# A change to a kernel

A Trainium2 kernel in raw Bass. Each change is traced through the code before it is run; then its result is given, and at the end why.

## The inputs

From the reference program:

~~~python
kernel_name = 'mk_conv_attn_hybrid_d2_conv_nhwc128_8b78d5'
~~~

The reference program's inputs, by name, type and shape:

~~~text
x: float32 [4, 32, 128, 128]
L0_conv_key_w: float32 [1, 16, 16, 9, 2]
L0_conv_key_skip_w: float32 [1, 16]
L0_conv_key_skip_b: float32 [16]
L0_conv_query_w: float32 [1, 16, 16, 9, 2]
L0_conv_query_skip_w: float32 [1, 16]
L0_conv_query_skip_b: float32 [16]
L0_conv_value_w: float32 [1, 16, 16, 9, 2]
L0_conv_value_skip_w: float32 [1, 16]
L0_conv_value_skip_b: float32 [16]
L0_conv_proj_w: float32 [16, 1, 32, 17, 2]
L0_conv_proj_skip_w: float32 [16, 1]
L0_conv_proj_skip_b: float32 [1]
L0_conv_norm1_g: float32 [1]
L0_conv_norm1_b: float32 [1]
L0_conv_attn_norm_g: float32 [1]
L0_conv_attn_norm_b: float32 [1]
L0_conv_norm2_g: float32 [1]
L0_conv_norm2_b: float32 [1]
L0_conv_mixer_w1: float32 [1, 1, 32, 17, 2]
L0_conv_mixer_skip_w1: float32 [1, 1]
L0_conv_mixer_skip_b1: float32 [1]
L0_conv_mixer_norm_g1: float32 [1]
L0_conv_mixer_norm_b1: float32 [1]
L0_conv_mixer_w2: float32 [1, 1, 32, 17, 2]
L0_conv_mixer_skip_w2: float32 [1, 1]
L0_conv_mixer_skip_b2: float32 [1]
L0_conv_mixer_norm_g2: float32 [1]
L0_conv_mixer_norm_b2: float32 [1]
L0_conv_mixer_out_g: float32 [1]
L0_conv_mixer_out_b: float32 [1]
L1_attn_rotation_params: float32 [16384]
L1_attn_entangle_params: float32 [16384]
L1_attn_Wq: float32 [128, 128]
L1_attn_Wk: float32 [128, 128]
L1_attn_Wv: float32 [128, 128]
L1_ffn_router_w: float32 [128, 8]
L1_ffn_router_b: float32 [8]
L1_ffn_expert_w: float32 [8, 128, 128]
L1_ffn_expert_b: float32 [8, 128]
~~~

## The kernel

This version passes the check below. Parts that the changes do not touch are left out, as marked.

~~~python
from contextlib import ExitStack
import numpy as np
# ... lines 3 to 8 stand in the diff
P = 128
NB, NT, NH, NW = 4, 32, 128, 128
NI = NB * NT
HEADS = 16
K33 = 33
FQ = 2 * K33
K17 = 17
FM = 2 * K17
ROWS = 2 * K17
NM = ROWS * K17
# ... lines 19 to 21 left out
GRP = 4
NG = NI // GRP
# ... lines 24 to 26 left out
D = 128
SEQ = NT * NH
KT = SEQ // P
QC = 512
NQC = SEQ // QC
# ... lines 32 to 37 left out
def tables():
# ... lines 39 to 48 left out
    low = np.zeros((ROWS, K17))
# ... lines 50 to 52 left out
    low[0, 0] = 1
# ... lines 54 to 64 left out
    at, where = 0, {}
# ... lines 66 to 74 left out
class Chain:
    def __init__(self, eng, sem):
        self.eng, self.sem, self.n, self.off = eng, sem, 0, 0
    def step(self, ins):
        ins.then_inc(self.sem, 1)
        self.n += 1
        self.eng.wait_ge(self.sem, self.off + self.n)
    def enter(self, it, per):
        self.before, self.per = self.n, per
# ... lines 84 to 87 left out
        self.off = 0
def reached(eng, sem, value):
    if not (isinstance(value, int) and value <= 0):
        eng.wait_ge(sem, value)
def over(ap, axis, n):
    shape = list(ap.shape)
    return ap.unsqueeze(axis).to_broadcast(shape[:axis] + [n] + shape[axis:])
def semaphores(nc, held, stage, names):
    made = {n: nc.alloc_semaphore(f"{stage}_{n}") for n in names.split()}
    held.extend(made.values())
# ... lines 98 to 105 stand in the diff
    m.keep = keep
    m.ident = keep[:, 0:P]
    m.tie = keep[:, P:].rearrange("p (i j) -> p i j", i=EXPERTS)
    small = sb(ctx, "small", [P, 208])
    m.sc = small[:, 0:len(SCALARS)]
    m.skips = small[:, 32:96]
    m.biases = small[:, 96:144]
    m.col = small[:, 144:176]
    m.gram = small[:, 176:208]
    m.ps = [ctx.enter_context(nc.psum_tensor(f"bank{i}", [P, 512], F32)) for i in range(8)]
    with ExitStack() as l0:
        c0 = where['dft'][0]
        m.tab = sb(l0, "table", [P, where['var'][1] - c0])
        def tab(name, rows=P):
            lo, hi = where[name]
            return m.tab[0:rows, lo - c0:hi - c0]
        m.dft = tab('dft')
        m.dft17 = m.dft.rearrange("p (s k) -> p s k", s=2)[:, :, 0:K17]
        m.rows, m.cols, m.batch, m.low, m.var = tab('rows', FM), tab('cols', FM), tab('batch'), tab('low'), tab('var')
        pair = sb(l0, "pair", [P, 2, 2 * NM])
        m.wraw = pair[0:64, 0, :].rearrange("p (r k c) -> p r k c", r=ROWS, c=2)
        m.weff = pair[0:64, 1, :].rearrange("p (c m) -> p c m", c=2)
        m.feat = pair[:, 0, :].rearrange("p (x y) -> p x y", x=FM)
# ... lines 129 to 140 left out
        m.turned = r[:, :]
# ... lines 142 to 156 left out
    m.mixD = b[:, 2048:2176]
    m.mixT = b[:, 2176:2304]
    m.mixA = b[:, 2304:2432]
    m.score, m.expo, m.prob = (b[:, 10496 + 512 * i:11008 + 512 * i].rearrange("p (h s) -> p h s", h=HEADS)
                               for i in range(3))
    m.dcq = b[0:1, 12804:13316].rearrange("p (h s) -> p h s", h=HEADS)
    m.dck = b[0:1, 13316:15364].rearrange("p (h t) -> p h t", h=HEADS)
    m.wk = b[:, 15364:16384]
    m.zprod = b[:, 0:4096].rearrange("p (s k h t) -> p s k h t", s=2, k=4, h=4)
# ... lines 166 to 181 stand in the diff
        m.lnT = sb(l2, "normed_T", [P, 2, GRP, P])
        m.rw = sb(l2, "router_weights", [P, EXPERTS])
        m.rb = sb(l2, "router_biases", [P, EXPERTS])
        m.eb = sb(l2, "expert_biases", [EXPERTS, D])
        m.gT = sb(l2, "gates_T", [EXPERTS, 2, GRP, P])
        m.pa = sb(l2, "scaled_a", [P, 2, 4, D])
        m.pb = sb(l2, "scaled_b", [P, 2, 4, D])
        m.pc = sb(l2, "scaled_sum", [P, 2, 4, D])
        m.y = sb(l2, "group_result", [P, 2, GRP, D])
# ... lines 191 to 193 left out
        m.fac = sb(l2, "row_factors", [P, 4, NI])
    return m
def stage_tokens(nc, held, m, ins, tok, const):
    s = semaphores(nc, held, "tokens", "tables x weights cleared scalars v sums averaged added rooted stored ready")
    x = ins['x'].rearrange("b t h w -> (b t) h w")
    Q = NH // 4
    nt = m.keep.shape[1]
    with nc.Block() as block:
        @block.sync
        def _(sp):
            for q in range(4):
                sp.dma_start(m.a[:, q * Q:q * Q + Q, :], x[:, q * Q:q * Q + Q, :]).then_inc(s.x, 16)
            sp.wait_ge(s.ready, 1)
            for q in range(4):
                sp.dma_start(tok[:, q * Q:q * Q + Q, :], m.a[:, q * Q:q * Q + Q, :]).then_inc(s.stored, 16)
            sp.wait_ge(s.stored, 64)
        @block.gpsimd
        def _(pool):
            pool.memset(m.wraw, 0.0).then_inc(s.cleared, 1)
            pool.memset(m.mixw, 0.0).then_inc(s.cleared, 1)
            pool.memset(m.turned, 0.0)
        @block.scalar
        def _(act):
# ... lines 217 to 219 left out
            with nc.allow_non_contiguous_dma(reason="skip weights and biases, a few numbers"):
                for i, n in enumerate(SCALARS):
                    src = ins[n]
                    if len(src.shape) == 2:
                        src = src.rearrange("a b -> (a b)")
                    act.dma_start(m.sc[:, i:i + 1], src.partition_broadcast(P)).then_inc(s.scalars, 16)
                for i, n in enumerate(['query', 'key', 'value', 'proj']):
                    w = ins[f'L0_conv_{n}_skip_w'].rearrange("a b -> (a b)")
                    act.dma_start(m.skips[:, 16 * i:16 * i + 16], w.partition_broadcast(P)).then_inc(s.scalars, 16)
                    if n == 'proj':
                        w = ins['L0_conv_proj_w'][:, 0]
                        act.dma_start(m.wraw[48:64, 0:16], w[:, 0:16]).then_inc(s.weights, 16)
                        act.dma_start(m.wraw[48:64, K17 + 1:ROWS], w[:, 31:15:-1]).then_inc(s.weights, 16)
# ... lines 233 to 236 left out
                    act.dma_start(m.wraw[16 * i:16 * i + 16, 0:8, 0:9], w[:, 0:8]).then_inc(s.weights, 16)
                    act.dma_start(m.wraw[16 * i:16 * i + 16, K17 + 1:K17 + 9, 0:9], w[:, 15:7:-1])\
                        .then_inc(s.weights, 16)
                load_mixer(act, m, ins, 1, s.weights)
            act.wait_ge(s.added, 1)
            act.activation(m.spare[:, 320:352], m.spare[:, 320:352], ACT.Sqrt).then_inc(s.rooted, 1)
            act.wait_ge(s.added, 2)
            act.activation(m.col[:, 4:5], m.col[:, 3:4], ACT.Sqrt).then_inc(s.rooted, 1)
            act.wait_ge(s.tables, 32)
            act.wait_ge(s.weights, 16 * 10)
            act.wait_ge(s.scalars, 16 * (len(SCALARS) + 7))
        @block.tensor
        def _(pe):
            pe.wait_ge(s.tables, 32)
            pe.wait_ge(s.sums, 1)
            pe.matmul(m.ps[0][:, 0:32], m.batch, m.spare[:, 192:224], start=True, stop=True).then_inc(s.averaged, 1)
            pe.wait_ge(s.sums, 2)
            pe.matmul(m.ps[1][:, 0:32], m.batch, m.spare[:, 352:384], start=True, stop=True).then_inc(s.averaged, 1)
        @block.vector
        def _(vec):
# ... lines 257 to 260 left out
            sq = m.spare[:, 448:512].rearrange("p (g k) -> p g k", g=32)
# ... lines 262 to 277 left out
            vec.tensor_scalar(rstd, m.ps[1][:, 0:32], EPS, None, ALU.add).then_inc(s.added, 1)
            vec.wait_ge(s.rooted, 1)
# ... lines 280 to 291 left out
            vec.tensor_scalar(m.col[:, 3:4], m.col[:, 3:4], EPS, None, ALU.add).then_inc(s.added, 1)
            vec.wait_ge(s.rooted, 2)
# ... lines 294 to 298 left out
def load_mixer(eng, m, ins, i, sem):
    w = ins[f'L0_conv_mixer_w{i}'][0, 0]
    eng.dma_start(m.mixw[:, 0:16], w[0:16].partition_broadcast(P)).then_inc(sem, 16)
    eng.dma_start(m.mixw[:, K17 + 1:ROWS], w[31:15:-1].partition_broadcast(P)).then_inc(sem, 16)
def stage_forward(nc, held, m, tok):
    s = semaphores(nc, held, "forward", "in0 in1 in2 in3 first copied second scaled v")
# ... lines 305 to 308 left out
    with nc.Block() as block:
        @block.sync
        def _(sp):
            def body(it):
                for u in range(UN):
                    g = it * UN + u
                    reached(sp, s.first, g - UN + 1)
                    sp.dma_start(m.load[:, u], tok_img[:, bass.ds(g * GRP, GRP), :]).then_inc(arrived[u], 16)
            body(0)
            with sp.Fori(1, NG // UN) as it:
                body(it)
# ... lines 320 to 341 left out
        def _(act):
            with act.Fori(0, NG // UN) as it:
                for u in range(UN):
                    g = it * UN + u
                    act.wait_ge(s.first, g + 1)
                    act.copy(m.half33[:, bass.ds(g * GRP, GRP), :],
                             m.ps[u % 2][:, 0:GRP * FQ].rearrange("p (t x) -> p t x", t=GRP)).then_inc(s.copied, 1)
        @block.vector
        def _(vec):
            c = Chain(vec, s.v)
            for r in range(rounds):
                vec.wait_ge(s.second, r + 1)
                vec.tensor_scalar(m.ft[:, r * per:r * per + per, :].rearrange("p x y -> p (x y)"),
                                  m.ps[4 + r % 4][:, 0:per * FQ], m.col[:, 0:1], None, ALU.mult)\
                    .then_inc(s.scaled, 1)
            vec.wait_ge(s.scaled, rounds)
            c.step(vec.tensor_scalar(m.ft[:, 0, 0:1], m.ft[:, 0, 0:1], m.col[:, 1:2], None, ALU.add))
# ... lines 359 to 365 left out
    c.step(vec.scalar_tensor_tensor(out=im[:, 0:K17], in0=sc, scalar=-1.0, in1=cs, op0=ALU.mult, op1=ALU.subtract))
def stage_modes(nc, held, m):
    s = semaphores(nc, held, "modes", "v modes weights high turned copied gram")
    R2 = 2.0 ** 0.5
    wt = m.weff.rearrange("p c (r k) -> p c r k", r=ROWS)
# ... lines 371 to 458 left out
def stage_weights(nc, held, m):
    s = semaphores(nc, held, "weights", "v")
    w = weight_views(m)
    with nc.Block() as block:
        @block.vector
        def _(vec):
# ... lines 465 to 471 left out
            low = over(m.low, 2, HEADS)
# ... lines 473 to 511 left out
    w.ar, w.ai, w.an, w.ur, w.ui, w.t1, w.t2, w.t3, w.t4 = big
    w.cg, w.cm = m.wk[:, 960:976], m.wk[:, 976:992]
    w.r1, w.mix = m.wk[:, 640:656], m.wk[:, 656:688]
    w.r2, w.r3, w.one = m.wk[:, 720:736], m.wk[:, 800:816], m.wk[:, 880:912]
    return w
def stage_scores(nc, held, m):
    s = semaphores(nc, held, "scores", "v a p0 p1 p2 p3 used done sub exp cleared probs turned copied mixed mixc")
# ... lines 519 to 521 left out
    with nc.Block() as block:
        def operands(k, j):
            a, part = left[j]
# ... lines 525 to 573 left out
        def _(act):
            for k in range(LOWT):
                if k:
                    act.wait_ge(s.used, 4 * (k - 1) + 4)
                a, part = left[3]
# ... lines 579 to 611 left out
def stage_mix(nc, held, m, mix):
# ... lines 613 to 617 left out
    with nc.Block() as block:
# ... lines 619 to 649 left out
        def _(act):
            for k, (m0, n) in enumerate(MT):
                act.wait_ge(s.turned, k + 1)
                src = m.ps[k % 3][:, 0:2 * P].rearrange("p (c n) -> p c n", c=2)[:, :, 0:n]
                act.copy(m.modes[:, :, m0:m0 + n], src).then_inc(s.copied, 1)
            copy_coefficients(act, m, s, len(MT))
        @block.sync
        def _(sp):
            sp.wait_ge(s.added, NCH)
            for q in range(4):
                sp.dma_start(mix[:, 32 * q:32 * q + 32, :], m.a[:, 32 * q:32 * q + 32, :]).then_inc(s.stored, 16)
            sp.wait_ge(s.stored, 64)
        @block.vector
        def _(vec):
# ... lines 664 to 670 left out
            for i, (k, q) in enumerate(steps):
# ... lines 672 to 674 left out
                for j, (part, u) in enumerate([(0, w.ur), (1, w.ui), (0, w.ui), (1, w.ur)]):
                    src = m.ps[2 * (i % 3) + part][0:n, :].rearrange("p (h t) -> p h t", h=4)
                    ins = vec.tensor_tensor(m.zprod[0:n, i % 2, j], src, over(u[0:n, k, 4 * q:4 * q + 4], 2, P), ALU.mult)
# ... lines 678 to 707 left out
    return vec.scalar_tensor_tensor(out=g[:, 0, :, 1], in0=ip, scalar=-1.0, in1=im_, op0=ALU.mult, op1=ALU.subtract)
# ... lines 709 to 734 left out
def banked(m, bank):
    return m.ps[bank][:, :].rearrange("p (t w) -> p t w", t=GRP)
def stage_inverse(nc, held, m, kind, mix=None, ins=None):
# ... lines 738 to 858 left out
    sc1, bi1, sc2, bi2, sa, sb = (m.aff[:, i, :] for i in range(6))
# ... lines 860 to 863 left out
        def _(pe):
            pe.wait_ge(s.ones, 1)
            for i, src in enumerate([total, t]):
                pe.wait_ge(s.sums, i + 1)
                pe.matmul(m.ps[i][:, 0:P], ones, src, start=True, stop=True).then_inc(s.summed, 1)
        @block.scalar
        def _(act):
            for i, (dst, src) in enumerate([(root, var), (root2, t)][:2 if kind == 'proj' else 1]):
                act.wait_ge(s.added, i + 1)
                act.activation(dst, src if i else root, ACT.Sqrt).then_inc(s.rooted, 1)
# ... lines 874 to 906 left out
def stage_attended(nc, held, m):
    s = semaphores(nc, held, "attended", "normed staged first copied")
    with nc.Block() as block:
        @block.vector
        def _(vec):
            def step(t, u):
# ... lines 913 to 919 left out
                if live(g):
                    vec.wait_ge(s.first, g + 1)
                    vec.tensor_copy(m.half17[:, bass.ds(g * GRP, GRP), :],
                                    m.ps[u % 2][:, 0:GRP * FM].rearrange("p (t x) -> p t x", t=GRP))\
                        .then_inc(s.copied, 1)
            sweep(vec, step, 2)
        @block.scalar
        def _(act):
            def step(t, u):
                act.wait_ge(s.normed, t + 1)
                reached(act, s.first, t - 1)
                for j in range(GRP):
                    img = bass.ds(t * GRP + j, 1)
                    e = act.activation(m.ust[:, u % 2, j, :], m.b[:, img, :].rearrange("p a w -> p (a w)"), ACT.Identity,
                                       scale=m.aff[:, 2, img], bias=m.aff[:, 3, img])
                e.then_inc(s.staged, 1)
            sweep(act, step, 0)
        @block.tensor
        def _(pe):
            def step(t, u):
                pe.wait_ge(s.staged, t + 1)
                reached(pe, s.copied, t - 1)
                for j in range(GRP):
                    mm = pe.matmul(m.ps[u % 2][:, j * FM:j * FM + FM], m.ust[:, u % 2, j, :], m.dft17,
                                   start=True, stop=True)
                mm.then_inc(s.first, 1)
            sweep(pe, step, 0)
def stage_mixer(nc, held, m, i):
    s = semaphores(nc, held, f"mixer{i}", "v second added rooted coef turned copied")
# ... lines 949 to 953 left out
    var, root, fac, con = (m.col[:, 16 + j:17 + j] for j in range(4))
    with nc.Block() as block:
        @block.tensor
        def _(pe):
            for r, (lo, hi) in enumerate(rounds):
                for xf in range(lo, hi):
                    mm = pe.matmul(m.ps[r][:, (xf - lo) * FM:(xf - lo) * FM + FM], m.half17[:, :, xf], m.dft17,
                                   start=True, stop=True)
                mm.then_inc(s.second, 1)
            turn_coefficients(pe, m, s, 0)
        @block.scalar
        def _(act):
            act.wait_ge(s.added, 1)
            act.activation(root, var, ACT.Sqrt).then_inc(s.rooted, 1)
            copy_coefficients(act, m, s, 0)
        @block.vector
        def _(vec):
# ... lines 971 to 989 left out
            vec.tensor_scalar(var, var, EPS, None, ALU.add).then_inc(s.added, 1)
            vec.wait_ge(s.rooted, 1)
# ... lines 992 to 996 left out
def stage_residual(nc, held, m, ins):
    s = semaphores(nc, held, "residual", "in0 in1 in2 in3 normed partly whole")
# ... lines 999 to 1001 left out
    with nc.Block() as block:
        @block.sync
        def _(sp):
            def body(it):
                for u in range(UN):
                    g = it * UN + u
                    reached(sp, s.whole, g - UN + 1)
                    sp.dma_start(load[:, u], x_img[:, bass.ds(g * GRP, GRP), :]).then_inc(arrived[u], 16)
# ... lines 1010 to 1013 left out
        def _(act):
            def step(t, u):
                for j in range(GRP):
                    img = bass.ds(t * GRP + j, 1)
                    a = m.a[:, img, :].rearrange("p a w -> p (a w)")
                    e = act.activation(a, a, ACT.Identity, scale=m.aff[:, 0, img], bias=m.aff[:, 1, img])
                e.then_inc(s.normed, 1)
            sweep(act, step, 0)
        @block.gpsimd
        def _(pool):
            def body(it):
                for u in range(UN):
                    g = it * UN + u
                    pool.wait_ge(arrived[u], (it + 1) * 16)
                    pool.tensor_tensor(group(m.b, g), group(m.b, g), load[:, u], ALU.add).then_inc(s.partly, 1)
            with pool.Fori(0, NG // UN) as it:
                body(it)
        @block.vector
        def _(vec):
            def step(t, u):
                if live(t):
                    reached(vec, s.whole, t)
                    vec.wait_ge(s.normed, t + 1)
# ... lines 1037 to 1039 left out
                if live(g):
                    if isinstance(g, int) and g == NG - 1:
                        vec.wait_ge(s.whole, NG)
                    for j in range(GRP):
                        img = bass.ds(g * GRP + j, 1)
                        vec.bn_stats(m.stat[:, img, :], m.b[:, img, :])
            sweep(vec, step, 1)
def row_factors(vec, c, st, fac, factor, rooted):
    mean, dev, t, q = (fac[:, i, :] for i in range(4))
    vec.tensor_tensor(t, st[:, :, 1], st[:, :, 4], ALU.add)
    c.step(vec.tensor_tensor(dev, st[:, :, 1], st[:, :, 4], ALU.subtract))
    vec.tensor_scalar(mean, t, 0.5, None, ALU.mult)
    c.step(vec.tensor_scalar(dev, dev, 0.5, None, ALU.mult))
    c.step(vec.tensor_tensor(dev, dev, dev, ALU.mult))
    c.step(vec.tensor_tensor(q, st[:, :, 2], st[:, :, 5], ALU.add))
    c.step(vec.scalar_tensor_tensor(out=dev, in0=q, scalar=1.0 / D, in1=dev, op0=ALU.mult, op1=ALU.add))
    vec.tensor_scalar(dev, dev, EPS, None, ALU.add).then_inc(factor, 1)
# ... lines 1057 to 1068 stand in the diff
            for i, n in enumerate(names):
                src = ins[n]
                if len(src.shape) == 1:
                    src = src.rearrange("(d e) -> d e", d=D)
                sp.dma_start(raw[:, i, :], src).then_inc(s.loaded, 16)
# ... lines 1074 to 1079 stand in the diff
            pe.wait_ge(s.mapsc, 1)
            for i in (0, 1):
                mm = pe.matmul(m.ps[6][:, i * D:i * D + D], rawT[:, i, :], rawT[:, 2 + i, :], start=True, stop=True)
            mm.then_inc(s.maps, 1)
            def step(t, u):
                pe.wait_ge(s.staged, t + 1)
                reached(pe, s.copied, t - 1)
                for j in range(GRP):
                    mm = pe.transpose(m.ps[u % 2][:, j * P:j * P + P], ln[:, u % 2, j, :], m.ident)
                mm.then_inc(s.turnedr, 1)
            sweep(pe, step, 0)
        @block.scalar
        def _(act):
            act.wait_ge(s.factor, 1)
            act.activation(fac[:, 1], fac[:, 1], ACT.Sqrt).then_inc(s.rooted, 1)
            def step(t, u):
                act.wait_ge(s.turnedr, t + 1)
                act.copy(group(m.a, t), banked(m, u % 2)).then_inc(s.copied, 1)
            sweep(act, step, 0)
        @block.vector
        def _(vec):
            c = Chain(vec, s.v)
# ... lines 1102 to 1107 stand in the diff
            vec.wait_ge(s.maps, 1)
            vec.wait_ge(s.mapsc, 1)
            vec.tensor_copy(m.maps[:, 0:2, :].rearrange("p k d -> p (k d)"), m.ps[6][:, 0:2 * D])
            vec.tensor_copy(m.maps[:, 2, :], rawT[:, 4, :])
            def step(t, u):
                reached(vec, s.turnedr, t - 1)
                for j in range(GRP):
                    img = t * GRP + j
                    e = vec.tensor_scalar(ln[:, u % 2, j, :], m.b[:, bass.ds(img, 1), :], fac[:, 0, bass.ds(img, 1)],
                                          fac[:, 1, bass.ds(img, 1)], ALU.subtract, ALU.mult)
                e.then_inc(s.staged, 1)
# ... lines 1119 to 1266 stand in the diff
    out_img = out.rearrange("b t h w -> h (b t) w")
    ONE = 1
    stored = [s.stored0, s.stored1]
    with nc.Block() as block:
        @block.sync
        def _(sp):
            with nc.allow_non_contiguous_dma(reason="weights of the experts, once"):
                sp.dma_start(m.w8[:, :].rearrange("p (e c) -> p e c", e=EXPERTS),
                             ins['L1_ffn_expert_w'].rearrange("e d c -> d e c")).then_inc(s.loaded, 16)
                sp.dma_start(m.rw[:, :], ins['L1_ffn_router_w']).then_inc(s.loaded, 16)
                sp.dma_start(m.rb[:, :], ins['L1_ffn_router_b'].partition_broadcast(P)).then_inc(s.loaded, 16)
                sp.dma_start(m.eb[:, :], ins['L1_ffn_expert_b']).then_inc(s.loaded, 16)
            with sp.Fori(0, NG // 2) as it:
                for u in (0, 1):
                    g = it * 2 + u
                    sp.wait_ge(s.result, g + 1)
                    sp.dma_start(out_img[:, bass.ds(g * GRP, GRP), :], m.y[:, u]).then_inc(stored[u], 16)
# ... lines 1284 to 1286 left out
        def _(pe):
            pe.wait_ge(s.loaded, 64)
            def experts(g, u, tiles):
                for j in tiles:
# ... lines 1291 to 1296 left out
                    mm.then_inc(s.tiles, 1)
            def step(t, u):
                if live(t):
                    pe.wait_ge(s.normed, t + 1)
# ... lines 1301 to 1303 left out
                    mm.then_inc(s.turned, 1)
# ... lines 1305 to 1312 left out
                if live(t):
                    pe.wait_ge(s.copied, t + 1)
# ... lines 1315 to 1329 left out
        def _(act):
            act.wait_ge(s.factor, 1)
            act.activation(m.fac[:, 1], m.fac[:, 1], ACT.Sqrt).then_inc(s.rooted, 1)
            def scale(g, u, tiles):
                for j in tiles:
                    n = g * GRP + j
                    act.wait_ge(s.tiles, n + 1)
# ... lines 1337 to 1341 left out
            def step(t, u):
                if live(t):
                    act.wait_ge(s.turned, t + 1)
                    reached(act, s.tiles, (t - 1) * GRP)
                    act.copy(m.lnT[:, u % 2], banked(m, 0)).then_inc(s.copied, 1)
# ... lines 1347 to 1349 left out
                if live(t):
                    act.wait_ge(s.shifted, t + 1)
                    act.activation(m.gt[:, u % 2, 1], m.gt[:, u % 2, 1], ACT.Exp).then_inc(s.exp, 1)
# ... lines 1353 to 1360 left out
        def _(pool):
            with pool.Fori(0, NI // 2) as it:
                for u in (0, 1):
                    n = it * 2 + u
                    pool.wait_ge(s.scaled_a, n + 1)
                    pool.wait_ge(s.scaled_b, n + 1)
                    pool.wait_ge(s.reduced, ONE + it * 2)
                    pool.tensor_tensor(m.pc[:, u], m.pa[:, u], m.pb[:, u], ALU.add).then_inc(s.scaled_sum, 1)
        @block.vector
        def _(vec):
            c = Chain(vec, s.v)
            vec.sem_inc(s.reduced, ONE)
            vec.wait_ge(s.loaded, 64)
            row_factors(vec, c, m.st, m.fac, s.factor, s.rooted)
            def normed(t, u):
# ... lines 1376 to 1380 left out
                e.then_inc(s.normed, 1)
            def weigh(g, u, tiles, before):
                for j in tiles:
                    n = g * GRP + j
                    vec.wait_ge(s.tiles, n + 1)
                    reached(vec, s.scaled_sum, n - 1)
                    src = m.ps[4 + 2 * (j % 2)][:, :].rearrange("p (e c) -> p e c", e=4)
# ... lines 1388 to 1449 left out
        held = []
# ... lines 1451 to 1482 left out
def kernel(**inputs):
# ... lines 1484 to 1487 left out
    for name in NAMES:
        a = np.ascontiguousarray(inputs[name])
        arrays[f"in_{name}"] = a
        ins[name] = nc.dram_tensor(f"in_{name}", a.shape, mybir.dt.from_np(a.dtype), kind="ExternalInput").ap()
# ... lines 1492 to 1498 left out
~~~

## The check

Each version is built for the chip and then run in the instruction-level simulator with its race detector on. The run must end, and the outputs must be finite and agree with the reference within bounds. A version can fail by a data race, a semaphore race, a deadlock, NaN or inf, wrong values, a read of memory that it has not written, or a refusal by the build. The simulator fills memory that was never written with NaN and refuses most reads of bytes that still belong to an earlier tile. The race detector takes semaphore waits and drains, with what follows from them, as order. Queue order serves between TensorE's matmuls and transposes, except in the row-tile case below; on another engine it does not order a compute instruction's write after an earlier compute instruction's read, whatever the distance. It also counts as data races, when nothing orders them, two engines on one PSUM bank and 32-partition quadrant, reads included; two matmuls from different row tiles of one tiling mode into one bank and quadrant; and two Pool instructions in which different Q7 cores both read or both write the same 16 partitions, the cores being counted from each operand's start partition. A wait on an engine's compute instruction covers its earlier compute instructions. Most reads of SBUF or PSUM bytes last written under another tensor's name are refused, padding included.

## Change 1, to the kernel above

~~~diff
--- before.py
+++ after.py
@@ -3,6 +3,8 @@
 import concourse.bass as bass
 from concourse import mybir
 F32 = mybir.dt.float32
+F32R = mybir.dt.float32r
+F16 = mybir.dt.float16
 ALU = mybir.AluOpType
 ACT = mybir.ActivationFunctionType
 AX = mybir.AxisListType
@@ -98,8 +100,8 @@
     return Names(made)
 def memory(nc, ctx, where):
     m = Views()
-    def sb(scope, name, shape):
-        return scope.enter_context(nc.sbuf_tensor(name, shape, F32))
+    def sb(scope, name, shape, dtype=F32):
+        return scope.enter_context(nc.sbuf_tensor(name, shape, dtype))
     m.a = sb(ctx, "images_a", [P, NI, NW])
     m.b = sb(ctx, "images_b", [P, NI, NW])
     keep = sb(ctx, "keep", [P, where['tie'][1]])
@@ -166,16 +168,23 @@
     m.zsum = b[:, 4096:8192].rearrange("p (c h t) -> p c h t", c=2, h=HEADS)
     m.st = sb(ctx, "row_stats", [P, NI, 6])
     with ExitStack() as l1:
-        m.kT = sb(l1, "keys_T", [P, SEQ])
-        m.qT = sb(l1, "queries_T", [P, SEQ])
-        m.q2 = sb(l1, "query_norms", [P, SEQ])
-        m.v = sb(l1, "values", [P, KT, D + 1])
+        m.scratch = sb(l1, "normed_scratch", [P, 3072])
+    with ExitStack() as l1:
+        m.kH = sb(l1, "keys_high", [P, SEQ], F32R)
+        m.kL = sb(l1, "keys_low", [P, SEQ], F32R)
+        m.v = sb(l1, "values", [P, KT, 2 * D + 2], F16)
+        m.qH = sb(l1, "queries_high", [P, 2, QC], F32R)
+        m.qL = sb(l1, "queries_low", [P, 2, QC], F32R)
+        m.q2 = sb(l1, "query_norms", [P, 2, QC])
         m.dist = sb(l1, "distances", [P, 2, QC])
-        m.prb = sb(l1, "weights", [P, 2, QC])
+        m.wt = sb(l1, "weights", [P, 2, QC])
+        m.wH = sb(l1, "weights_high", [P, 2, QC], F16)
+        m.wL = sb(l1, "weights_low", [P, 2, QC], F16)
         m.maps = sb(l1, "maps", [P, 3, D])
+        m.unit = sb(l1, "value_units", [P, D])
+        m.halves = sb(l1, "halves", [P, P])
         m.k2 = sb(l1, "key_norms", [P, KT])
         m.rden = sb(l1, "reciprocals", [P, 8])
-        m.halves = sb(l1, "halves", [P, P])
     with ExitStack() as l2:
         m.ln = sb(l2, "normed", [P, 2, GRP, D])
         m.w8 = sb(l2, "expert_weights", [P, EXPERTS * D])
@@ -1057,12 +1066,13 @@
     vec.wait_ge(rooted, 1)
     c.step(vec.reciprocal(dev, dev))
 def stage_normed(nc, held, m, ins):
-    s = semaphores(nc, held, "normed", "v loaded turned mapsc maps done rooted factor staged turnedr copied")
+    s = semaphores(nc, held, "normed", "v loaded turned mapsc maps done rooted factor staged turnedr copied scaled units")
     names = ['L1_attn_rotation_params', 'L1_attn_entangle_params', 'L1_attn_Wq', 'L1_attn_Wk', 'L1_attn_Wv']
-    raw = m.kT[:, 0:640].rearrange("p (k d) -> p k d", k=5)
-    rawT = m.kT[:, 640:1280].rearrange("p (k d) -> p k d", k=5)
-    fac = m.kT[:, 1280:1280 + 4 * NI].rearrange("p (k t) -> p k t", k=4)
-    ln = m.qT[:, 0:1024].rearrange("p (s t w) -> p s t w", s=2, t=GRP)
+    raw = m.scratch[:, 0:640].rearrange("p (k d) -> p k d", k=5)
+    rawT = m.scratch[:, 640:1280].rearrange("p (k d) -> p k d", k=5)
+    fac = m.scratch[:, 1280:1280 + 4 * NI].rearrange("p (k t) -> p k t", k=4)
+    ln = m.scratch[:, 1792:2816].rearrange("p (s t w) -> p s t w", s=2, t=GRP)
+    diag, unit = m.scratch[:, 2816:2944], m.scratch[:, 2944:2948]
     with nc.Block() as block:
         @block.sync
         def _(sp):
@@ -1074,6 +1084,8 @@
         @block.tensor
         def _(pe):
             pe.wait_ge(s.loaded, 80)
+            pe.wait_ge(s.scaled, 1)
+            pe.matmul(m.ps[7][:, 0:D], m.halves[:, :], diag, start=True, stop=True).then_inc(s.units, 1)
             for i in range(5):
                 mm = pe.transpose(m.ps[4 + i // 4][:, (i % 4) * D:(i % 4) * D + D], raw[:, i, :], m.ident)
             mm.then_inc(s.turned, 1)
@@ -1102,6 +1114,17 @@
             row_factors(vec, c, m.stat, fac, s.factor, s.rooted)
             vec.memset(m.halves[:, :], 0.5)
             vec.memset(m.v[:, :, D:D + 1], 1.0)
+            vec.wait_ge(s.loaded, 80)
+            vec.tensor_reduce(unit[:, 0:1], raw[:, 4, :], AX.X, ALU.max)
+            c.step(vec.tensor_reduce(unit[:, 1:2], raw[:, 4, :], AX.X, ALU.min))
+            c.step(vec.scalar_tensor_tensor(out=unit[:, 2:3], in0=unit[:, 1:2], scalar=-1.0, in1=unit[:, 0:1],
+                                            op0=ALU.mult, op1=ALU.max))
+            c.step(vec.tensor_scalar(unit[:, 2:3], unit[:, 2:3], 1e-30, None, ALU.max))
+            c.step(vec.reciprocal(unit[:, 3:4], unit[:, 2:3]))
+            vec.tensor_scalar(diag, m.ident, unit[:, 2:3], None, ALU.mult)
+            vec.tensor_scalar(raw[:, 4, :], raw[:, 4, :], unit[:, 3:4], None, ALU.mult).then_inc(s.scaled, 1)
+            vec.wait_ge(s.units, 1)
+            vec.tensor_scalar(m.unit[:, :], m.ps[7][:, 0:D], 2.0, None, ALU.mult)
             vec.wait_ge(s.turned, 1)
             vec.tensor_copy(rawT[:, 0:4, :].rearrange("p k d -> p (k d)"), m.ps[4][:, :])
             vec.tensor_copy(rawT[:, 4, :], m.ps[5][:, 0:D]).then_inc(s.mapsc, 1)
@@ -1119,148 +1142,254 @@
             sweep(vec, step, 0)
 LEAD = 3
 def stage_attention(nc, held, m):
-    s = semaphores(nc, held, "attn", "proj_k proj_q proj_v k_copied k_squared q_copied q_squared v_copied q_norm k_norm "
-                   "q_norm_copied k_norm_copied turned v_stored scores dist inner outer summed recip added")
+    s = semaphores(nc, held, "attn", "proj_k proj_v k_high k_low k_squared k_norm k_norm_copied v_copied turned v_high "
+                   "v_low proj_q q_high q_low q_squared q_norm q_norm_copied scores dist inner outer high low "
+                   "summed_high summed_low recip moved merged scaled added")
     a = m.a[:, :, :].rearrange("p a b -> p (a b)")
-    vst, sq = m.dist[:, 0, :], m.prb
     NC = SEQ // 512
-    ONE = 1
+    START = 2
     TILES = NQC * KT
     with nc.Block() as block:
         @block.tensor
         def _(pe):
-            for sem in (s.k_norm, s.q_norm, s.turned, s.summed):
-                pe.sem_inc(sem, ONE)
+            for sem in (s.summed_high, s.summed_low):
+                pe.sem_inc(sem, START)
+            def project_queries(c, finished):
+                pe.wait_ge(s.added, START + finished)
+                pe.wait_ge(s.q_norm_copied, START + c)
+                pe.matmul(m.ps[3][:, :], m.maps[:, 0, :], a[:, bass.ds(c * QC, QC)], start=True, stop=True)\
+                    .then_inc(s.proj_q, 1)
+            def query_norms(c, slot):
+                pe.wait_ge(s.q_squared, c + 1)
+                pe.wait_ge(s.q_low, c + 1)
+                pe.matmul(m.ps[3][:, :], m.halves[:, :], m.q2[:, slot, :], start=True, stop=True).then_inc(s.q_norm, 1)
+            def norm_and_turn(b, ch):
+                n = b * NC + ch
+                pe.wait_ge(s.k_squared, n + 1)
+                for j in range(4):
+                    mm = pe.matmul(m.ps[6][:, ch * 4 + j:ch * 4 + j + 1], m.wt[:, ch % 2, j * P:j * P + P],
+                                   m.halves[:, 0:1], start=True, stop=True)
+                mm.then_inc(s.k_norm, 1)
+                if ch >= 2:
+                    pe.wait_ge(s.v_low, n - 1)
+                pe.wait_ge(s.v_copied, n + 1)
+                for j in range(4):
+                    mm = pe.transpose(m.ps[7 if ch % 2 else 2][:, j * P:j * P + P], m.dist[:, ch % 2, j * P:j * P + P],
+                                      m.ident)
+                mm.then_inc(s.turned, 1)
             with pe.Fori(0, NB) as b:
-                pe.wait_ge(s.dist, ONE + b * TILES)
-                pe.wait_ge(s.added, ONE + b * (NQC * 4))
+                pe.wait_ge(s.dist, START + b * TILES)
+                pe.wait_ge(s.merged, START + b * (NQC * 4))
+                project_queries(b * NQC, b * NQC)
                 for ch in range(NC):
                     n = b * NC + ch
                     src = a[:, bass.ds(n * 512, 512)]
-                    pe.wait_ge(s.k_copied, ONE + n)
-                    pe.matmul(m.ps[0][:, :], m.maps[:, 1, :], src, start=True, stop=True).then_inc(s.proj_k, 1)
-                    pe.wait_ge(s.q_copied, ONE + n)
-                    pe.wait_ge(s.q_squared, ONE + n)
-                    pe.matmul(m.ps[1][:, :], m.maps[:, 0, :], src, start=True, stop=True).then_inc(s.proj_q, 1)
-                    pe.wait_ge(s.v_copied, ONE + n)
-                    pe.matmul(m.ps[2][:, :], m.maps[:, 2, :], src, start=True, stop=True).then_inc(s.proj_v, 1)
-                    pe.wait_ge(s.q_norm_copied, ONE + n)
-                    pe.wait_ge(s.q_squared, ONE + n + 1)
-                    pe.matmul(m.ps[3][:, :], m.halves[:, :], sq[:, 1, :], start=True, stop=True).then_inc(s.q_norm, 1)
-                    pe.wait_ge(s.k_norm_copied, ONE + n)
-                    pe.wait_ge(s.k_squared, ONE + n + 1)
-                    for j in range(4):
-                        mm = pe.matmul(m.ps[4][:, j:j + 1], sq[:, 0, j * P:j * P + P], m.halves[:, 0:1],
-                                       start=True, stop=True)
-                    mm.then_inc(s.k_norm, 1)
-                    pe.wait_ge(s.v_stored, ONE + n)
-                    pe.wait_ge(s.v_copied, ONE + n + 1)
-                    for j in range(4):
-                        mm = pe.transpose(m.ps[5][:, j * P:j * P + P], vst[:, j * P:j * P + P], m.ident)
-                    mm.then_inc(s.turned, 1)
-                for sem in (s.k_copied, s.q_copied, s.q_squared, s.v_stored, s.q_norm_copied, s.k_norm_copied):
-                    pe.wait_ge(sem, ONE + (b + 1) * NC)
-                def run(qc, first, last):
-                    n0 = (b * NQC + qc) * KT
+                    if ch >= 2:
+                        pe.wait_ge(s.k_low, n - 1)
+                        pe.wait_ge(s.k_squared, n - 1)
+                    pe.matmul(m.ps[ch % 2][:, :], m.maps[:, 1, :], src, start=True, stop=True).then_inc(s.proj_k, 1)
+                    if ch >= 2:
+                        pe.wait_ge(s.v_copied, n - 1)
+                    pe.matmul(m.ps[4 + ch % 2][:, :], m.maps[:, 2, :], src, start=True, stop=True).then_inc(s.proj_v, 1)
+                    if ch == 0:
+                        query_norms(b * NQC, 0)
+                    else:
+                        norm_and_turn(b, ch - 1)
+                norm_and_turn(b, NC - 1)
+                for sem in (s.k_low, s.k_squared, s.v_low, s.v_copied):
+                    pe.wait_ge(sem, (b + 1) * NC)
+                pe.wait_ge(s.k_norm_copied, b + 1)
+                def run(qc, slot, first, last):
+                    c = b * NQC + qc
+                    n0 = c * KT
                     def scores(k):
-                        if not first or k >= 4:
-                            pe.wait_ge(s.dist, ONE + n0 + k - 3)
-                        q = bass.ds((qc + k // KT) * QC, QC)
-                        pe.matmul(m.ps[k % 4][:, :], m.kT[:, k % KT * P:k % KT * P + P], m.qT[:, q],
-                                  start=True, stop=True).then_inc(s.scores, 1)
+                        tile, q = k % KT, (slot + k // KT) % 2
+                        if k == KT:
+                            pe.wait_ge(s.q_low, c + 2)
+                        if not first or k >= LEAD:
+                            pe.wait_ge(s.dist, START + n0 + k + 1 - (2 if tile < 2 else 3))
+                        for i, (key, query) in enumerate(((m.kH, m.qH), (m.kL, m.qH), (m.kH, m.qL))):
+                            mm = pe.matmul(m.ps[tile % 3][:, :], key[:, tile * P:tile * P + P], query[:, q, :],
+                                           start=(i == 0), stop=(i == 2))
+                        mm.then_inc(s.scores, 1)
+                    def sum_low(k):
+                        pe.wait_ge(s.low, START + n0 + k + 1)
+                        for j in range(4):
+                            mm = pe.matmul(m.ps[4 + j][:, 0:D + 1], m.wL[:, k % 2, j * P:j * P + P],
+                                           m.v[:, k, 0:D + 1], start=False, stop=(k == KT - 1))
+                        mm.then_inc(s.summed_low, 1)
                     if first:
                         for k in range(LEAD):
                             scores(k)
                     for k in range(KT):
                         if k + LEAD < (KT if last else KT + LEAD):
                             scores(k + LEAD)
-                        pe.wait_ge(s.outer, ONE + n0 + k + 1)
-                        if k == 0 and not first:
-                            pe.wait_ge(s.added, ONE + (b * NQC + qc) * 4)
+                        if k == 8 and not last:
+                            project_queries(c + 1, c)
+                        if k == 16 and not last:
+                            query_norms(c + 1, 1 - slot)
+                        pe.wait_ge(s.high, START + n0 + k + 1)
                         for j in range(4):
-                            mm = pe.matmul(m.ps[4 + j][:, 0:D + 1], m.prb[:, k % 2, j * P:j * P + P], m.v[:, k, :],
-                                           start=(k == 0), stop=(k == KT - 1))
-                        mm.then_inc(s.summed, 1)
-                run(0, True, False)
-                with pe.Fori(1, NQC - 1) as qc:
-                    run(qc, False, False)
-                run(NQC - 1, False, True)
+                            if k == 0 and not first:
+                                pe.wait_ge(s.merged, START + (c - 1) * 4 + j + 1)
+                            mm = pe.matmul(m.ps[4 + j][:, 0:2 * D + 1], m.wH[:, k % 2, j * P:j * P + P],
+                                           m.v[:, k, 0:2 * D + 1], start=(k == 0), stop=(k == KT - 1))
+                        mm.then_inc(s.summed_high, 1)
+                        if k > 0:
+                            sum_low(k - 1)
+                    sum_low(KT - 1)
+                run(0, 0, True, False)
+                with pe.Fori(0, NQC // 2 - 1) as pair:
+                    for i in (1, 2):
+                        run(pair * 2 + i, i % 2, False, False)
+                run(NQC - 1, 1, False, True)
         @block.vector
         def _(vec):
-            for sem in (s.q_copied, s.q_norm_copied, s.k_norm_copied, s.v_stored, s.dist, s.added):
-                vec.sem_inc(sem, ONE)
+            for sem in (s.q_norm_copied, s.dist, s.high, s.merged, s.added):
+                vec.sem_inc(sem, START)
+            def split_queries(c, slot):
+                vec.wait_ge(s.proj_q, c + 1)
+                vec.tensor_copy(m.qH[:, slot, :], m.ps[3][:, :]).then_inc(s.q_high, 1)
+                vec.wait_ge(s.q_high, c + 1)
+                vec.tensor_tensor(m.qL[:, slot, :], m.ps[3][:, :], m.qH[:, slot, :], ALU.subtract).then_inc(s.q_low, 1)
             with vec.Fori(0, NB) as b:
-                for ch in range(NC):
+                split_queries(b * NQC, 0)
+                for ch in range(NC + 1):
                     n = b * NC + ch
-                    vec.wait_ge(s.proj_q, n + 1)
-                    vec.tensor_copy(m.qT[:, ch * 512:ch * 512 + 512], m.ps[1][:, :]).then_inc(s.q_copied, 1)
-                    vec.wait_ge(s.q_norm, ONE + n + 1)
-                    vec.tensor_copy(m.q2[:, ch * 512:ch * 512 + 512], m.ps[3][:, :]).then_inc(s.q_norm_copied, 1)
-                    vec.wait_ge(s.k_norm, ONE + n + 1)
-                    vec.tensor_copy(m.k2[:, 4 * ch:4 * ch + 4], m.ps[4][:, 0:4]).then_inc(s.k_norm_copied, 1)
-                    vec.wait_ge(s.turned, ONE + n + 1)
-                    vec.tensor_copy(m.v[:, 4 * ch:4 * ch + 4, 0:D], m.ps[5][:, :].rearrange("p (j d) -> p j d", j=4))\
-                        .then_inc(s.v_stored, 1)
-                vec.wait_ge(s.q_norm_copied, ONE + (b + 1) * NC)
-                vec.wait_ge(s.k_norm_copied, ONE + (b + 1) * NC)
-                def distances(qc, k, first):
-                    n0 = (b * NQC + qc) * KT
-                    vec.wait_ge(s.scores, n0 + k + 1)
-                    vec.wait_ge(s.outer, ONE + (n0 + k - 1 if k >= 2 or not first else n0))
-                    vec.scalar_tensor_tensor(out=m.dist[:, k % 2, :], in0=m.ps[k % 4][:, :], scalar=m.k2[:, k:k + 1],
-                                             in1=m.q2[:, bass.ds(qc * QC, QC)], op0=ALU.subtract,
-                                             op1=ALU.subtract).then_inc(s.dist, 1)
+                    part = slice(ch * 512, ch * 512 + 512)
+                    if ch < NC:
+                        vec.wait_ge(s.proj_k, n + 1)
+                        vec.tensor_copy(m.kH[:, part], m.ps[ch % 2][:, :]).then_inc(s.k_high, 1)
+                    if ch > 0:
+                        tiles = slice(4 * ch - 4, 4 * ch)
+                        vec.wait_ge(s.v_high, n)
+                        vec.tensor_tensor(m.v[:, tiles, D + 1:2 * D + 1],
+                                          m.ps[2 if ch % 2 else 7][:, :].rearrange("p (j d) -> p j d", j=4),
+                                          m.v[:, tiles, 0:D], ALU.subtract).then_inc(s.v_low, 1)
+                    if ch < NC:
+                        vec.wait_ge(s.k_high, n + 1)
+                        vec.tensor_tensor(m.kL[:, part], m.ps[ch % 2][:, :], m.kH[:, part], ALU.subtract)\
+                            .then_inc(s.k_low, 1)
+                vec.wait_ge(s.k_norm, (b + 1) * NC)
+                vec.tensor_copy(m.k2[:, :], m.ps[6][:, 0:KT]).then_inc(s.k_norm_copied, 1)
+                vec.wait_ge(s.k_norm_copied, b + 1)
+                def distances(qc, slot, k):
+                    c = b * NQC + qc + k // KT
+                    t, slot = (b * NQC + qc) * KT + k, (slot + k // KT) % 2
+                    if k % KT == 0:
+                        vec.wait_ge(s.q_norm_copied, START + c + 1)
+                    vec.wait_ge(s.scores, t + 1)
+                    vec.wait_ge(s.outer, START + t - 1)
+                    vec.scalar_tensor_tensor(out=m.dist[:, k % 2, :], in0=m.ps[k % KT % 3][:, :],
+                                             scalar=m.k2[:, k % KT:k % KT + 1], in1=m.q2[:, slot, :],
+                                             op0=ALU.subtract, op1=ALU.subtract).then_inc(s.dist, 1)
+                def high_part(qc, k):
+                    t = (b * NQC + qc) * KT + k
+                    vec.wait_ge(s.outer, START + t + 1)
+                    vec.wait_ge(s.summed_high, START + t - 1)
+                    vec.wait_ge(s.low, START + t - 1)
+                    vec.tensor_copy(m.wH[:, k % 2, :], m.wt[:, k % 2, :]).then_inc(s.high, 1)
                 def finish(qc):
                     c = b * NQC + qc
-                    rows = [bass.ds(b * KT + qc * 4 + j, 1) for j in range(4)]
-                    vec.wait_ge(s.summed, ONE + c * KT + KT)
+                    vec.wait_ge(s.summed_high, START + (c + 1) * KT)
+                    vec.wait_ge(s.summed_low, START + (c + 1) * KT)
                     for j in range(4):
-                        e = vec.reciprocal(m.rden[:, j:j + 1], m.ps[4 + j][:, D:D + 1])
-                    e.then_inc(s.recip, 1)
-                    vec.wait_ge(s.recip, c + 1)
+                        vec.reciprocal(m.rden[:, j:j + 1], m.ps[4 + j][:, D:D + 1])
+                        e = vec.tensor_copy(m.ps[3][:, j * D:j * D + D], m.ps[4 + j][:, D + 1:2 * D + 1])
+                        e.then_inc(s.moved, 1)
                     for j in range(4):
-                        x = m.b[:, rows[j], :].rearrange("p a d -> p (a d)")
-                        vec.scalar_tensor_tensor(out=x, in0=m.ps[4 + j][:, 0:D], scalar=m.rden[:, j:j + 1], in1=x,
-                                                 op0=ALU.mult, op1=ALU.add).then_inc(s.added, 1)
-                    vec.wait_ge(s.added, ONE + c * 4 + 4)
+                        part = m.ps[3][:, j * D:j * D + D]
+                        vec.wait_ge(s.moved, c * 4 + j + 1)
+                        vec.tensor_tensor(part, m.ps[4 + j][:, 0:D], part, ALU.add).then_inc(s.merged, 1)
+                    for j in range(4):
+                        part = m.ps[3][:, j * D:j * D + D]
+                        vec.wait_ge(s.merged, START + c * 4 + j + 1)
+                        e = vec.scalar_tensor_tensor(out=part, in0=part, scalar=m.rden[:, j:j + 1], in1=m.unit[:, :],
+                                                     op0=ALU.mult, op1=ALU.mult)
+                    e.then_inc(s.scaled, 1)
+                    vec.wait_ge(s.scaled, c + 1)
+                    x = m.b[:, bass.ds(c * 4, 4), :]
+                    vec.tensor_tensor(x, banked(m, 3), x, ALU.add).then_inc(s.added, 1)
+                    vec.wait_ge(s.added, START + c + 1)
                     vec.tensor_copy(m.rden[:, 4:8], m.rden[:, 0:4])
                     for j in range(4):
-                        vec.bn_stats(m.st[:, rows[j], :], m.b[:, rows[j], :])
-                def run(qc, first):
+                        row = bass.ds(c * 4 + j, 1)
+                        vec.bn_stats(m.st[:, row, :], m.b[:, row, :])
+                def run(qc, slot, first, last):
                     for k in range(KT):
-                        distances(qc, k, first)
-                        if k == 1 and not first:
+                        if k + 1 < KT or not last:
+                            distances(qc, slot, k + 1)
+                        high_part(qc, k)
+                        if k == 0 and not first:
                             finish(qc - 1)
-                run(0, True)
-                with vec.Fori(1, NQC) as qc:
-                    run(qc, False)
+                        if k == 10 and not last:
+                            split_queries(b * NQC + qc + 1, 1 - slot)
+                distances(0, 0, 0)
+                run(0, 0, True, False)
+                with vec.Fori(0, NQC // 2 - 1) as pair:
+                    for i in (1, 2):
+                        run(pair * 2 + i, i % 2, False, False)
+                run(NQC - 1, 1, False, True)
                 finish(NQC - 1)
         @block.scalar
         def _(act):
-            for sem in (s.k_copied, s.k_squared, s.q_squared, s.v_copied, s.outer):
-                act.sem_inc(sem, ONE)
+            act.sem_inc(s.outer, START)
+            def square_queries(c, slot):
+                act.wait_ge(s.proj_q, c + 1)
+                act.wait_ge(s.q_low, c + 1)
+                act.activation(m.q2[:, slot, :], m.ps[3][:, :], ACT.Square).then_inc(s.q_squared, 1)
+            def copy_norms(c, slot):
+                act.wait_ge(s.q_norm, c + 1)
+                act.copy(m.q2[:, slot, :], m.ps[3][:, :]).then_inc(s.q_norm_copied, 1)
             with act.Fori(0, NB) as b:
-                for ch in range(NC):
+                act.wait_ge(s.low, START + b * TILES)
+                act.wait_ge(s.summed_high, START + b * TILES)
+                act.wait_ge(s.summed_low, START + b * TILES)
+                square_queries(b * NQC, 0)
+                for ch in range(NC + 1):
                     n = b * NC + ch
-                    act.wait_ge(s.proj_k, n + 1)
-                    act.wait_ge(s.k_norm, ONE + n)
-                    act.activation(sq[:, 0, :], m.ps[0][:, :], ACT.Square).then_inc(s.k_squared, 1)
-                    act.copy(m.kT[:, ch * 512:ch * 512 + 512], m.ps[0][:, :]).then_inc(s.k_copied, 1)
-                    act.wait_ge(s.q_copied, ONE + n + 1)
-                    act.wait_ge(s.q_norm, ONE + n)
-                    act.activation(sq[:, 1, :], m.ps[1][:, :], ACT.Square).then_inc(s.q_squared, 1)
-                    act.wait_ge(s.proj_v, n + 1)
-                    act.wait_ge(s.turned, ONE + n)
-                    act.copy(vst, m.ps[2][:, :]).then_inc(s.v_copied, 1)
-                act.wait_ge(s.k_norm, ONE + (b + 1) * NC)
-                with act.Fori(0, NQC) as qc:
+                    if ch < NC:
+                        act.wait_ge(s.proj_k, n + 1)
+                        if ch >= 2:
+                            act.wait_ge(s.k_norm, n - 1)
+                        act.activation(m.wt[:, ch % 2, :], m.ps[ch % 2][:, :], ACT.Square).then_inc(s.k_squared, 1)
+                        act.wait_ge(s.proj_v, n + 1)
+                        if ch >= 2:
+                            act.wait_ge(s.turned, n - 1)
+                        act.copy(m.dist[:, ch % 2, :], m.ps[4 + ch % 2][:, :]).then_inc(s.v_copied, 1)
+                    if ch == 0:
+                        copy_norms(b * NQC, 0)
+                    else:
+                        act.wait_ge(s.turned, n)
+                        act.copy(m.v[:, 4 * ch - 4:4 * ch, 0:D],
+                                 m.ps[2 if ch % 2 else 7][:, :].rearrange("p (j d) -> p j d", j=4)).then_inc(s.v_high, 1)
+                act.wait_ge(s.k_norm, (b + 1) * NC)
+                def run(qc, slot, last):
                     n0 = (b * NQC + qc) * KT
                     for k in range(KT):
-                        act.wait_ge(s.dist, ONE + n0 + k + 1)
+                        act.wait_ge(s.dist, START + n0 + k + 1)
                         act.activation(m.dist[:, k % 2, :], m.dist[:, k % 2, :], ACT.Exp, scale=2.0).then_inc(s.inner, 1)
+                        act.wait_ge(s.low, START + n0 + k - 1)
                         act.wait_ge(s.inner, n0 + k + 1)
-                        act.wait_ge(s.summed, ONE + (n0 + k - 1 if k >= 2 else n0))
-                        act.activation(m.prb[:, k % 2, :], m.dist[:, k % 2, :], ACT.Exp).then_inc(s.outer, 1)
+                        act.activation(m.wt[:, k % 2, :], m.dist[:, k % 2, :], ACT.Exp).then_inc(s.outer, 1)
+                        if k == 10 and not last:
+                            square_queries(b * NQC + qc + 1, 1 - slot)
+                        if k == 18 and not last:
+                            copy_norms(b * NQC + qc + 1, 1 - slot)
+                run(0, 0, False)
+                with act.Fori(0, NQC // 2 - 1) as pair:
+                    for i in (1, 2):
+                        run(pair * 2 + i, i % 2, False)
+                run(NQC - 1, 1, True)
+        @block.gpsimd
+        def _(pool):
+            pool.sem_inc(s.low, START)
+            with pool.Fori(0, NB * NQC) as c:
+                for k in range(KT):
+                    pool.wait_ge(s.high, START + c * KT + k + 1)
+                    pool.wait_ge(s.summed_low, START + c * KT + k - 1)
+                    pool.tensor_tensor(m.wL[:, k % 2, :], m.wt[:, k % 2, :], m.wH[:, k % 2, :], ALU.subtract)\
+                        .then_inc(s.low, 1)
 def stage_experts(nc, held, m, ins, out):
     s = semaphores(nc, held, "experts", "loaded v factor rooted normed turned copied logits shifted exp gates gates_turned "
                    "gates_copied biased tiles scaled_a scaled_b scaled_sum reduced partly result stored0 stored1")
~~~

### Trace

1. The diff, hunk by hunk.
 - Names `F32R`, `F16`; `sb` takes a dtype.
 - `memory`: a `normed_scratch` scope closes before `keys_high` opens. New `kH`, `kL`, `qH`, `qL` (F32R), `v`, `wH`, `wL` (F16), `wt`, `unit`; `kT`, `qT`, `prb` go.
 - `stage_normed`: `raw`, `rawT`, `fac`, `ln` move to scratch; `diag`, `unit`, bank 7, semaphores `scaled` and `units`.
 - `stage_attention`, TensorE: keys and values alternate banks 0/1 and 4/5, key norms in 6, transposes in 2/7, queries in 3; scores use banks 0 to 2, sums 4 to 7.
 - VectorE: splits into high and low parts, `finish` through bank 3. ScalarE: squares, value copies, two exponentials. Pool: `wL`.

2. Space. Old scope: 3·16384 + 16512 + 8192 + 1536 + 128 + 32 + 512 = 76064 bytes. New scope: 2·16384 + 32·258·2 (16512) + 3·4096 + 2·4096 + 2·2048 + 1536 + 512 + 512 + 128 + 32 = 76576. Growth is 512 bytes. The printed persistent tensors add 65536·2 + 832 + 3072, plus `keep`, whose width depends on left-out lines. The printed parts without `keep` come to 211552 against about 212800 usable. No refusal follows from the printed sum, though the margin is narrow.

3. Does scratch clobber tensors filled in the same stage? Scratch covers 12288 bytes, inside `kH` (16384). `halves`, `v`, `maps` and `unit` lie beyond it, and `kH` is written by `vec.tensor_copy(m.kH[:, part], ...)` before any score reads it. The names are respected.

4. Value scaling. Row d of `raw[:, 4, :]` is divided by its largest magnitude, and `diag` holds that magnitude on the diagonal. `halves` times `diag` gives half of it in every row, and the copy multiplies by 2.0. The `halves` memset precedes `.then_inc(s.scaled, 1)` on VectorE, so `pe.wait_ge(s.scaled, 1)` covers it. The TensorE transposes of `raw` come after the same wait, so they see the scaled rows. This closes.

5. Score banks. Tile 30 sits in bank 0, 31 in bank 1, and the next tile 0 (k=32) in bank 0. `scores(32)` waits for START+n0+31, which is tile 30's distance. `scores(33)` waits for n0+32, which is tile 31's. Tile 3 waits for n0+1, tile 0's. Banks are free at each reuse. VectorE issues `distances(k+1)` before `high_part(k)`, so TensorE at k=29 gets distance 30 without needing its own later sum. No cycle.

6. Bank 3. At k=8 TensorE waits for `added` ≥ START+c, met by `finish(c-1)` at VectorE's k=0. At k=10 VectorE splits. ScalarE squares only after `act.wait_ge(s.q_low, c + 1)`, so the two readers are ordered. TensorE overwrites bank 3 with norms after `q_squared` and `q_low`. ScalarE's `copy_norms` precedes `finish`, because `distances` for tile 0 waits for `q_norm_copied`. Bank 3 is well ordered.

7. Slots of `wt`, `wH`, `wL`. At t ScalarE waits for `low` ≥ START+t-1, so Pool's read of t-2 is finished, and Pool's own wait on `high` covers VectorE's read. `high_part` waits for `summed_high` and `low` of t-2, and Pool waits for `summed_low` of t-2. Preloads of START=2 make t=0 and 1 pass. These close. Between batches ScalarE waits for `low`, `summed_high` and `summed_low` at START+b·TILES before reusing `wt` and `dist`.

8. Key banks 0 and 1 during projection. Who reads `m.ps[ch % 2]` after `proj_k`? VectorE:
 `vec.wait_ge(s.proj_k, n + 1)`, then `vec.tensor_copy(m.kH[:, part], m.ps[ch % 2][:, :])`, later the `kL` subtract behind `k_high`.
 ScalarE:
 `act.wait_ge(s.proj_k, n + 1)`, for ch ≥ 2 `act.wait_ge(s.k_norm, n - 1)`, then `act.activation(m.wt[:, ch % 2, :], m.ps[ch % 2][:, :], ACT.Square)`.
 Both read all 128 partitions of one bank. Does anything order them?

9. Trip b=0, ch=0, n=0. VectorE finishes `split_queries`, waits for `proj_k` ≥ 1 and copies bank 0. ScalarE waits for `q_low` ≥ 1 in `square_queries`, squares bank 3, waits for `proj_k` ≥ 1 and squares bank 0. The `q_low` edge orders ScalarE after the query split only, and the `kH` copy comes later on VectorE. ScalarE never waits for `k_high` or `k_low`, and VectorE does not wait for `k_squared`. The two reads of bank 0 are unordered.

10. Could an indirect edge supply the order at other trips? At ch=2, n=2, ScalarE waits for `k_norm` ≥ 1, which TensorE raises after `k_squared` of chunk 0. `proj_k` of chunk 2 waits for `k_low` and `k_squared` of chunk 0. Both concern the earlier use of bank 0 and do nothing between the two new readers. VectorE's `v_high` wait comes between its `kH` copy and `kL` subtract; at n=2 it wants `v_high` ≥ 2. ScalarE raises that after its Square of chunk 2, so there the Square precedes `kL`, but `kH` stays unordered with the Square. At ch=0 there is no `v_high` wait, and `kL` is unordered as well. The same holds at ch=7.
 The Trainium skill's PSUM page says that two engines on one bank and quadrant at once collide, reads against reads included, and that colliding readers mostly get wrong data. The detector counts it as a data race.

11. Value banks. ScalarE alone reads banks 4/5. For banks 2/7, ScalarE copies the high part after `turned`, and VectorE subtracts after `v_high`. Ordered. Bank 6 is read by VectorE alone, after all `k_norm`.

12. `finish`. `vec.tensor_tensor(part, m.ps[4 + j][:, 0:D], part, ALU.add)` takes both tensor inputs from PSUM, banks 4+j and 3. The Trainium skill's PSUM page allows a VectorE instruction one tensor input from PSUM; given two, the chip reads the second as zeros and reports no error. The `wH`·`vL` term would be lost. The skill names no build refusal for this, so whether the build stops here is not settled by the printed lines. It is a second fault, possibly a refusal and otherwise an error in the values.

13. Weighing. The unordered reads of banks 0 and 1 by VectorE and ScalarE are met at the first key chunk, on every schedule, since no semaphore joins them. The two-PSUM add comes later at run time and would rank first only if the builder rejects it. The forecast is a data race on PSUM bank 0, between the `kH` copy and the key Square.

Verdict before the run: it fails with a data race (chance of passing: 4 in 100).

### Result

The version was refused by the build.

~~~text
AssertionError: tensor_tensor: in0 and in1 cannot both be in PSUM; an instruction reads at most one non-scalar input from PSUM (copy one to SBUF first)
  line 1246, in stage_attention: @block.vector
  line 1331, in _: run(pair * 2 + i, i % 2, False, False)
  line 1324, in run: finish(qc - 1)
  line 1303, in finish: vec.tensor_tensor(part, m.ps[4 + j][:, 0:D], part, ALU.add).then_inc(s.merged, 1)
~~~

## Why change 1 failed

Another version passed the same check. Against the failing version (the hunks that bear on the fault; one other is left out):

~~~diff
--- before.py
+++ after.py
@@ -1291,16 +1291,18 @@
                     vec.tensor_copy(m.wH[:, k % 2, :], m.wt[:, k % 2, :]).then_inc(s.high, 1)
                 def finish(qc):
                     c = b * NQC + qc
+                    def low(j):
+                        return a[:, bass.ds(c * QC + j * D, D)]
                     vec.wait_ge(s.summed_high, START + (c + 1) * KT)
                     vec.wait_ge(s.summed_low, START + (c + 1) * KT)
                     for j in range(4):
                         vec.reciprocal(m.rden[:, j:j + 1], m.ps[4 + j][:, D:D + 1])
-                        e = vec.tensor_copy(m.ps[3][:, j * D:j * D + D], m.ps[4 + j][:, D + 1:2 * D + 1])
+                        e = vec.tensor_copy(low(j), m.ps[4 + j][:, D + 1:2 * D + 1])
                         e.then_inc(s.moved, 1)
                     for j in range(4):
                         part = m.ps[3][:, j * D:j * D + D]
                         vec.wait_ge(s.moved, c * 4 + j + 1)
-                        vec.tensor_tensor(part, m.ps[4 + j][:, 0:D], part, ALU.add).then_inc(s.merged, 1)
+                        vec.tensor_tensor(part, m.ps[4 + j][:, 0:D], low(j), ALU.add).then_inc(s.merged, 1)
                     for j in range(4):
                         part = m.ps[3][:, j * D:j * D + D]
                         vec.wait_ge(s.merged, START + c * 4 + j + 1)
@@ -1349,10 +1351,6 @@
                 for ch in range(NC + 1):
                     n = b * NC + ch
                     if ch < NC:
-                        act.wait_ge(s.proj_k, n + 1)
-                        if ch >= 2:
-                            act.wait_ge(s.k_norm, n - 1)
-                        act.activation(m.wt[:, ch % 2, :], m.ps[ch % 2][:, :], ACT.Square).then_inc(s.k_squared, 1)
                         act.wait_ge(s.proj_v, n + 1)
                         if ch >= 2:
                             act.wait_ge(s.turned, n - 1)
@@ -1363,6 +1361,11 @@
                         act.wait_ge(s.turned, n)
                         act.copy(m.v[:, 4 * ch - 4:4 * ch, 0:D],
                                  m.ps[2 if ch % 2 else 7][:, :].rearrange("p (j d) -> p j d", j=4)).then_inc(s.v_high, 1)
+                    if ch < NC:
+                        act.wait_ge(s.k_low, n + 1)
+                        if ch >= 2:
+                            act.wait_ge(s.k_norm, n - 1)
+                        act.activation(m.wt[:, ch % 2, :], m.ps[ch % 2][:, :], ACT.Square).then_inc(s.k_squared, 1)
                 act.wait_ge(s.k_norm, (b + 1) * NC)
                 def run(qc, slot, last):
                     n0 = (b * NQC + qc) * KT
~~~

The message names the line in `finish`: `vec.tensor_tensor(part, m.ps[4 + j][:, 0:D], part, ALU.add)`. `part` is `m.ps[3][:, j * D:j * D + D]`, so in0 lies in bank 4+j and in1 in bank 3, both PSUM.

The rule is that a VectorE instruction takes at most one tensor input from PSUM. The Trainium skill's PSUM page states it, and the message enforces it as a builder assertion.

`run(0, 0, True, False)` has `first` set and skips `finish`. The first call comes in the loop body, at `if k == 0 and not first: finish(qc - 1)`, where the traceback stands. The assertion fires while the program is being assembled, before any race detector can run.

The first printed hunk removes it. `vec.tensor_copy(low(j), ...)` now puts the low sum in SBUF, in `a[:, bass.ds(c * QC + j * D, D)]`, and the add reads `low(j)` as in1. Bank 3 is only its output. This is a cure: the value added is the same. The borrowed columns are chunk c of the images, already projected; the sums that raise `s.summed_high` and `s.summed_low` come after those matmuls in TensorE order, and VectorE waits for both.

On a chip. The build refuses this version, so no program exists and nothing reaches a chip.

The trace in hindsight. Step 12 quoted the right line and the right rule, but left open "whether the build stops here", and step 13 ranked it below the race because it "comes later at run time". That ordering was assumed. The check lists a refusal by the build, and a refusal comes before any simulation. The two `m.ps` operands and the skill's limit of one were reason to rank a refusal first.

The race of steps 8 to 10 follows from the printed waits, but was not run in the refused version. The passing version does not have it: the second and third printed hunks move the key `ACT.Square` behind `act.wait_ge(s.k_low, n + 1)`, after both VectorE reads of the bank.

Step 10's "The same holds at ch=7" is false if it means that no `v_high` wait exists there. VectorE does wait for `v_high` at ch=7, so Square precedes the `kL` subtract; only the `kH` copy stays unordered.

To carry over. When a change merges partial sums from PSUM, check for each VectorE `tensor_tensor` that at most one tensor input is a PSUM view, following local names such as `part` to their tensor. An operand that the builder refuses outranks a race, because the build stops first.
